# Gated cross-attention, then a top-2 mixture-of-experts feed-forward with fixed expert capacity

A Trainium2 kernel in raw Bass, and a series of changes to it. Each change is traced through the code, then its result is given.

The first block runs eight groups of four 128-token tiles through normalisation, attention over 77 context rows, the residual sum, a second normalisation and the router logits; `xg` and `xn2` are double-buffered, and a second block turns the logits into gather, scatter and gate tables. The expert block loops over 8 experts, each with ten row tiles (`ST`) and eight weight chunks (`NCH`) taken in four pairs. The sync engine loads weights and Pool gathers rows and scatter-adds results. The scalar and vector engines split operands into a rounded head and a rest, the tensor engine does three products per pair of operands, and the vector engine sums the chunks in `y`. Within a block, counting semaphores order the engines; in the printed code they are never lowered, so each wait names a running total.

## The inputs

The reference program's inputs, by name, type and shape:

~~~text
x: float32 [2, 2048, 512]
ctx_1024: float32 [2, 77, 512]
g_xattn: float32 [1]
g_ffn: float32 [1]
L0_xattn_Wq: float32 [512, 512]
L0_xattn_bq: float32 [512]
L0_xattn_Wk: float32 [512, 512]
L0_xattn_bk: float32 [512]
L0_xattn_Wv: float32 [512, 512]
L0_xattn_bv: float32 [512]
L0_ffn_router_gate: float32 [512, 8]
L0_ffn_gate_w: float32 [8, 512, 2048]
L0_ffn_up_w: float32 [8, 512, 2048]
L0_ffn_down_w: float32 [8, 2048, 512]
~~~

## The kernel

This version passes the check below. Parts that the changes do not touch are left out, as marked.

~~~python
import concourse.bass as bass
from concourse import mybir
from contextlib import ExitStack
f32 = mybir.dt.float32
f32r = mybir.dt.float32r
bf16 = mybir.dt.bfloat16
i32 = mybir.dt.int32
ALU = mybir.AluOpType
ACT = mybir.ActivationFunctionType
AX = mybir.AxisListType
P = 128
B, S, H = 2, 2048, 512
T = B * S
KV = 77
E = 8
TOPK = 2
I = 2048
CAP = int(1.25 * ((T * TOPK + E - 1) // E))
HC = H // P
NT = T // P
GT = 4
NG = NT // GT
ST = CAP // P
DROPPED = 1 << 20
EPS = 1e-5
IC = 256
NI = IC // P
NCH = I // IC
BLOCKS = [(0, 512), (512, 512), (1024, 256)]
UNITS = NI * len(BLOCKS)
XPREP = 3
def flamingo_layer(nc, x, ctx_in, g_xattn, g_ffn, Wq, bq, Wk, bk, Wv, bv, router, gate_w, up_w, down_w, out):
    xn2_rows = nc.dram_tensor("xn2_rows", (T, H), f32, kind="Internal").ap()
# ... lines 34 to 36 left out
    def row(v):
        return v.rearrange("(a n) -> a n", a=1)
    whole = ExitStack()
    with whole:
        def keeper(ctx):
            def sb(name, shape, dt=f32):
                return ctx.enter_context(nc.sbuf_tensor(name, shape, dt))
            def pb(name, shape, dt=f32):
                return ctx.enter_context(nc.psum_tensor(name, shape, dt))
            def sem(name):
                return ctx.enter_context(nc.semaphore(name))
            return sb, pb, sem
        sb, pb, sem = keeper(whole)
        waited = {name: sem(f"waited_{name}") for name in ("pool", "dve", "pe")}
        def wait_alone(eng, s, value):
            name = {nc.gpsimd.engine: "pool", nc.vector.engine: "dve", nc.tensor.engine: "pe"}[eng.engine]
            eng.wait_ge(s, value)
            eng.sem_inc(waited[name], 1)
        ident = sb("ident", [P, P])
        ffn_tanh = sb("ffn_tanh", [P, 1])
        gather_row = sb("gather_row", [P, E + 1, ST], i32)
        scatter_row = sb("scatter_row", [P, E, ST], i32)
        slot_gate = sb("slot_gate", [P, E, ST])
        w_raw = [[sb(f"w_raw{n}_{c}", [P, 1024]) for c in range(3)] for n in range(2)]
        w_loaded = [[sem(f"w_loaded{n}_{c}") for c in range(3)] for n in range(2)]
        def load_chunk(eng, e, c, n):
            for k, w in enumerate((gate_w, up_w)):
                src = w[bass.ds(e, 1), :, bass.ds(c * IC, IC)].rearrange("a (k p) i -> p (a k) i", p=P)
                eng.dma_start(w_raw[n][k][:, :].rearrange("p (k i) -> p k i", k=HC), src)\
                   .then_inc(w_loaded[n][k], 16)
            src = down_w[bass.ds(e, 1), bass.ds(c * IC, IC), :].rearrange("a (k p) h -> p (a k) h", p=P)
            eng.dma_start(w_raw[n][2][:, :].rearrange("p (k h) -> p k h", k=NI), src)\
               .then_inc(w_loaded[n][2], 16)
        routing = whole.enter_context(ExitStack())
        sb, pb, sem = keeper(routing)
        logits = pb("logits", [P, NT, 16])
        with ExitStack() as ctx:
# ... lines 74 to 102 left out
            KT = sb("KT", [P, HC, B * KV])
# ... lines 104 to 121 left out
            x_in = [sem(f"x_in{n}") for n in range(2)]
            stats_done, mv_done, rstd_done = sem("stats_done"), sem("mv_done"), sem("rstd_done")
            veps_done, veps2_done = sem("veps_done"), sem("veps2_done")
            stats2_done, mv2_done, rstd2_done = sem("stats2_done"), sem("mv2_done"), sem("rstd2_done")
            shift2_done = sem("shift2_done")
            xn_ready, xn_transposed, xnT_ready = sem("xn_ready"), sem("xn_transposed"), sem("xnT_ready")
# ... lines 128 to 132 left out
            x1_stored = [sem(f"x1_stored{n}") for n in range(2)]
            xn2_stored = [sem(f"xn2_stored{n}") for n in range(2)]
            block = ctx.enter_context(nc.Block())
            @block.sync
            def _(sp):
                sp.dma_start(ctx_s[:, :, :], ctx_in.rearrange("b k h -> k b h")).then_inc(small_in, 16)
                for n, v in enumerate((bq, bk, bv)):
                    sp.dma_start(bias_s[:, n, :], row(v)).then_inc(small_in, 16)
                sp.dma_start(g_s[:, 0:1], row(g_xattn).to_broadcast([P, 1])).then_inc(g_in, 16)
                sp.dma_start(g_s[:, 1:2], row(g_ffn).to_broadcast([P, 1])).then_inc(g_in, 16)
                sp.dma_start(xg[0][:, :, :], x_v[:, 0:GT, :]).then_inc(x_in[0], 16)
                sp.dma_start(Wk_s[:, :, :], Wk.rearrange("(k p) n -> p k n", p=P)).then_inc(k_in, 16)
                sp.dma_start(Wq_s[:, :, :], Wq.rearrange("(k p) n -> p k n", p=P)).then_inc(q_in, 16)
                sp.dma_start(Wv_s[:, :, :], Wv.rearrange("(k p) n -> p k n", p=P)).then_inc(v_in, 16)
                sp.dma_start(R_s[:, :, :], router.rearrange("(k p) n -> p k n", p=P)).then_inc(router_in, 16)
                sp.dma_start(xg[1][:, :, :], x_v[:, GT:2 * GT, :]).then_inc(x_in[1], 16)
                sp.dma_start(out[T:T + CAP, :].rearrange("(p a) h -> p (a h)", p=P),
                             x.rearrange("b s h -> (b s) h")[0:CAP, :].rearrange("(p a) h -> p (a h)", p=P))\
                  .then_inc(trash_filled, 16)
                with sp.Fori(1, NG // 2) as i:
                    for n in range(2):
                        sp.wait_ge(x1_stored[n], i * 16)
                        sp.wait_ge(xn2_ready, i * (2 * GT) + (n - 1) * GT)
                        sp.dma_start(xg[n][:, :, :], x_v[:, bass.ds(i * (2 * GT) + n * GT, GT), :])\
                          .then_inc(x_in[n], 16)
                for n in range(2):
                    load_chunk(sp, 0, n, n)
                sp.wait_ge(trash_filled, 16)
                for n in range(2):
                    sp.wait_ge(x1_stored[n], 16 * (NG // 2))
                    sp.wait_ge(xn2_stored[n], 16 * (NG // 2))
            @block.gpsimd
            def _(pool):
                pool.memset(ident[:, :], 0.0).then_inc(ident_zero, 1)
                pool.memset(half[:, :], -0.5).then_inc(half_ready, 1)
                pool.memset(ones[:, :], 1.0).then_inc(ones_ready, 1)
                pool.wait_ge(ident_zero, 1)
                pool.affine_select(out=ident[:, :], in_=ident[:, :], compare_op=ALU.not_equal, fill=1.0,
                                   base=0, pattern=[[-1, P]], channel_multiplier=1).then_inc(ident_ready, 1)
                pool.wait_ge(half_ready, 1)
                with pool.Fori(0, NG) as g:
                    wait_alone(pool, mv_done, g * GT + GT)
                    pool.tensor_scalar(veps[:, :], mv[:, :, 1], EPS, None, ALU.add).then_inc(veps_done, 1)
                    pool.wait_ge(veps_done, g + 1)
                    pool.tensor_tensor(rstd[:, :], veps[:, :], half[:, :], ALU.pow).then_inc(rstd_done, 1)
                    wait_alone(pool, mv2_done, g * GT + GT)
                    pool.tensor_scalar(veps2[:, :], mv2[:, :, 1], EPS, None, ALU.add).then_inc(veps2_done, 1)
                    pool.wait_ge(veps2_done, g + 1)
                    pool.tensor_tensor(rstd2[:, :], veps2[:, :], half[:, :], ALU.pow).then_inc(rstd2_done, 1)
                    pool.tensor_scalar(negmean2[:, :], mv2[:, :, 0], -1.0, None, ALU.mult).then_inc(rstd2_done, 1)
                    wait_alone(pool, rstd2_done, g * 2 + 2)
                    pool.tensor_tensor(shift2[:, :], negmean2[:, :], rstd2[:, :], ALU.mult).then_inc(shift2_done, 1)
            @block.vector
            def _(dve):
                dve.wait_ge(tanh_done, 1)
                nc.vector.tensor_scalar(v_scale[:, :], g_s[:, 0:1], float(H) ** -0.5, None, ALU.mult)\
                  .then_inc(v_scale_ready, 1)
                def group(i, n):
                    t0 = i * (2 * GT) + n * GT
                    g1 = i * 2 + n + 1
                    dve.wait_ge(x_in[n], i * 16 + 16)
                    for j in range(GT):
                        nc.vector.bn_stats(stats[:, j, :], xg[n][:, j, :]).then_inc(stats_done, 1)
                    for j in range(GT):
                        wait_alone(dve, stats_done, t0 + (j + 1))
                        nc.vector.bn_aggr(mv[:, j, :], stats[:, j, :]).then_inc(mv_done, 1)
                    dve.wait_ge(mv_done, t0 + GT)
                    dve.wait_ge(rstd_done, g1)
                    for j in range(GT):
                        nc.vector.tensor_scalar(xn[:, j, :], xg[n][:, j, :], mv[:, j, 0:1], rstd[:, j:j + 1],
                                                ALU.subtract, ALU.mult).then_inc(xn_ready, 1)
                    dve.wait_ge(scores_done, t0 + GT)
                    nc.vector.tensor_reduce(negmax[:, :], sc[n][:, :, 0:KV], AX.X, ALU.max, negate=True)\
                      .then_inc(negmax_done, 1)
                    dve.wait_ge(exp_done, t0 + GT)
                    nc.vector.reciprocal(rsum[:, :], esum[:, :]).then_inc(rsum_done, 1)
                    dve.wait_ge(rsum_done, g1)
                    for j in range(GT):
                        dve.wait_ge(attn_done, t0 + (j + 1))
                        nc.vector.scalar_tensor_tensor(xg[n][:, j, :], op[j % 2][:, :], rsum[:, j:j + 1],
                                                       xg[n][:, j, :], ALU.mult, ALU.add).then_inc(x1_done, 1)
                    for j in range(GT):
                        dve.wait_ge(x1_done, t0 + (j + 1))
                        nc.vector.bn_stats(stats2[:, j, :], xg[n][:, j, :]).then_inc(stats2_done, 1)
                    for j in range(GT):
                        wait_alone(dve, stats2_done, t0 + (j + 1))
                        nc.vector.bn_aggr(mv2[:, j, :], stats2[:, j, :]).then_inc(mv2_done, 1)
                with dve.Fori(0, NG // 2) as i:
                    for n in range(2):
                        group(i, n)
            @block.scalar
            def _(act):
                act.wait_ge(g_in, 32)
                nc.scalar.activation(g_s[:, 0:1], g_s[:, 0:1], ACT.Tanh).then_inc(tanh_done, 1)
                nc.scalar.activation(ffn_tanh[:, :], g_s[:, 1:2], ACT.Tanh)
                pre = [0]
                def evacuate(dst, src, scale=None):
                    pre[0] += 1
                    act.wait_ge(pre_pe, pre[0])
                    if scale is None:
                        nc.scalar.activation(dst, src, ACT.Copy).then_inc(pre_act, 1)
                    else:
                        nc.scalar.activation(dst, src, ACT.Copy, scale=scale).then_inc(pre_act, 1)
                for b in range(B):
                    evacuate(ctxT[:, :, b * KV:(b + 1) * KV], tp[b][:, :, 0:KV])
                evacuate(bqT[:, :], tp[0][:, 0, 0:HC])
                for d in range(HC):
                    evacuate(KT[:, d, :], tp[(d + 1) % 2][:, 0:2, :].rearrange("p a n -> p (a n)")[:, 0:B * KV])
                evacuate(bqK[:, :], tp[1][0:1, 0:2, :].rearrange("p a n -> p (a n)")[:, 0:B * KV])
                for d in range(HC):
                    evacuate(WqT[:, d, :], tp[d % 2][:, :, :].rearrange("p a n -> p (a n)"))
                for d in range(HC):
                    evacuate(A_s[:, d, :], tp[d % 2][:, 0:2, :].rearrange("p a n -> p (a n)")[:, 0:B * KV])
                act.wait_ge(v_scale_ready, 1)
                for b in range(B):
                    evacuate(V_s[:, b, :], tp[b][0:KV, :, :].rearrange("p a n -> p (a n)"), v_scale[0:KV, :])
                def group(i, n):
                    t0 = i * (2 * GT) + n * GT
                    g1 = i * 2 + n + 1
                    for j in range(GT):
                        act.wait_ge(xn_transposed, t0 + (j + 1))
                        nc.scalar.activation(xnT[:, j, :, :], tp[j % 2][:, :, :], ACT.Copy).then_inc(xnT_ready, 1)
                    act.wait_ge(negmax_done, g1)
                    for j in range(GT):
                        nc.scalar.activation(ex[:, j, :], sc[n][:, j, 0:KV], ACT.Exp, bias=negmax[:, j:j + 1],
                                             scale=1.0, accum_out=esum[:, j:j + 1]).then_inc(exp_done, 1)
                    act.wait_ge(ex_transposed, t0 + GT)
                    nc.scalar.activation(exT[:, :, :], ep[0:KV, :, :], ACT.Copy).then_inc(exT_ready, 1)
                    act.wait_ge(shift2_done, g1)
                    act.wait_ge(xn2_stored[n], i * 16)
                    for j in range(GT):
                        nc.scalar.activation(xn2[n][:, j, :], xg[n][:, j, :], ACT.Identity,
                                             bias=shift2[:, j:j + 1], scale=rstd2[:, j:j + 1]).then_inc(xn2_ready, 1)
                    act.wait_ge(x1_done, t0 + GT)
                    act.dma_start(out_v[:, bass.ds(t0, GT), :], xg[n][:, :, :]).then_inc(x1_stored[n], 16)
                    for j in range(GT):
                        act.wait_ge(xn2_transposed, t0 + (j + 1))
                        nc.scalar.activation(xn2T[:, j, :, :], tp[j % 2][:, :, :], ACT.Copy).then_inc(xn2T_ready, 1)
                    act.wait_ge(xn2_ready, t0 + GT)
                    act.dma_start(xn2_v[:, bass.ds(t0, GT), :], xn2[n][:, :, :]).then_inc(xn2_stored[n], 16)
                with act.Fori(0, NG // 2) as i:
                    for n in range(2):
                        group(i, n)
            @block.tensor
            def _(pe):
                pe.wait_ge(ident_ready, 1)
# ... lines 279 to 281 left out
                def bank_free(last_reader):
                    if last_reader > 0:
                        pe.wait_ge(pre_act, last_reader)
                def flat(n):
                    return tp[n][:, :, :].rearrange("p a n -> p (a n)")
                def ended(last):
                    last.then_inc(pre_pe, 1)
                    done[0] += 1
                for b in range(B):
                    for k in range(HC):
                        last = nc.tensor.transpose(tp[b][:, k, 0:KV], ctx_s[:, b, k * P:(k + 1) * P],
                                                   ident[0:KV, 0:KV])
                    ended(last)
# ... lines 295 to 333 left out
                def group(i, n):
                    t0 = i * (2 * GT) + n * GT
                    batch = i // (NG // 2 // B)
                    def transpose_xn(j):
                        pe.wait_ge(xn_ready, t0 + (j + 1))
                        if j >= 2:
                            pe.wait_ge(xnT_ready, t0 + (j - 1))
                        for k in range(HC):
                            last = nc.tensor.transpose(tp[j % 2][:, k, :], xn[:, j, k * P:(k + 1) * P], ident[:, :])
                        last.then_inc(xn_transposed, 1)
                    def scores(j):
                        pe.wait_ge(xnT_ready, t0 + (j + 1))
                        for k in range(HC):
                            nc.tensor.matmul(sc[n][:, j, 0:KV], xnT[:, j, k, :], A_s[:, k, bass.ds(batch * KV, KV)],
                                             start=(k == 0), stop=False)
                        nc.tensor.matmul(sc[n][:, j, 0:KV], ones[0:1, 0:P], bqK[0:1, bass.ds(batch * KV, KV)],
                                         start=False, stop=True).then_inc(scores_done, 1)
                    def transpose_exp(j):
                        pe.wait_ge(exp_done, t0 + (j + 1))
                        nc.tensor.transpose(ep[0:KV, j, :], ex[:, j, :], ident[:, :]).then_inc(ex_transposed, 1)
                    def attend(j):
                        pe.wait_ge(exT_ready, i * 2 + (n + 1))
                        if j >= 2:
                            pe.wait_ge(x1_done, t0 + (j - 1))
                        nc.tensor.matmul(op[j % 2][:, :], exT[:, j, :], V_s[:, bass.ds(batch, 1), :].rearrange("p a h -> p (a h)"),
                                         start=True, stop=True).then_inc(attn_done, 1)
                    def transpose_xn2(j):
                        pe.wait_ge(xn2_ready, t0 + (j + 1))
                        if j >= 2:
                            pe.wait_ge(xn2T_ready, t0 + (j - 1))
                        for k in range(HC):
                            last = nc.tensor.transpose(tp[j % 2][:, k, :], xn2[n][:, j, k * P:(k + 1) * P], ident[:, :])
                        last.then_inc(xn2_transposed, 1)
                    def route(j):
                        pe.wait_ge(xn2T_ready, t0 + (j + 1))
                        dst = logits[:, bass.ds(t0 + j, 1), 0:E].rearrange("p a e -> p (a e)")
                        for k in range(HC):
                            last = nc.tensor.matmul(dst, xn2T[:, j, k, :], R_s[:, k, :], start=(k == 0), stop=(k == HC - 1))
                        last.then_inc(logits_done, 1)
                    def staggered(first, second):
                        first(0)
                        first(1)
                        for j in range(GT):
                            second(j)
                            if j + 2 < GT:
                                first(j + 2)
# ... lines 380 to 388 left out
        with ExitStack() as ctx:
            sb, pb, sem = keeper(ctx)
            TE = [P, NT, E]
# ... lines 392 to 454 left out
            N_CONSTS = 11
            BITS = 30
            @block.gpsimd
            def _(pool):
                pool.memset(all_ones[:, :], 1.0).then_inc(consts, 1)
                pool.memset(before[:, :], 1.0).then_inc(consts, 1)
                pool.wait_ge(consts, 2)
                pool.affine_select(out=before[:, :], in_=before[:, :], compare_op=ALU.is_gt, fill=0.0,
                                   base=0, pattern=[[1, P]], channel_multiplier=-1).then_inc(consts, 1)
                pool.iota(order[:, :], [[-1, E]], base=E, channel_multiplier=0,
                          allow_small_or_imprecise_dtypes=True).then_inc(consts, 1)
                pool.iota(token[:, :], [[P, NT]], base=0, channel_multiplier=1,
                          allow_small_or_imprecise_dtypes=True).then_inc(consts, 1)
                pool.iota(slot_no[:, :], [[1, P]], base=0, channel_multiplier=0,
                          allow_small_or_imprecise_dtypes=True).then_inc(consts, 1)
                pool.iota(tile_edge[:, :], [[P, ST + 1]], base=0, channel_multiplier=0,
                          allow_small_or_imprecise_dtypes=True).then_inc(consts, 1)
                pool.iota(trash_row[:, :], [[P, ST]], base=T, channel_multiplier=1,
                          allow_small_or_imprecise_dtypes=True).then_inc(consts, 1)
                for n in range(2):
                    pool.memset(scan[n][:, :, 0:16], 0.0).then_inc(consts, 1)
                pool.memset(gather_row[:, E, :], 0).then_inc(consts, 1)
            @block.scalar
            def _(act):
                act.wait_ge(exp_in, 1)
                nc.scalar.activation(prob[:, :, :], shifted[:, :, :], ACT.Exp).then_inc(exp_out, 1)
            @block.vector
            def _(dve):
                chain = [0]
                def then(ins):
                    ins.then_inc(step, 1)
                    chain[0] += 1
                    dve.wait_ge(step, chain[0])
                def over_e(v):
                    return v.unsqueeze(2).to_broadcast(TE)
# ... lines 490 to 497 left out
                def top(values, best, hot_one):
                    then(nc.vector.tensor_reduce(best, values, AX.X, ALU.max))
                    then(nc.vector.tensor_tensor(tie[:, :, :], values, over_e(best), ALU.is_equal))
                    then(nc.vector.tensor_tensor(tie[:, :, :], tie[:, :, :], order[:, :].unsqueeze(1).to_broadcast(TE), ALU.mult))
                    then(nc.vector.tensor_reduce(pick[:, :], tie[:, :, :], AX.X, ALU.max))
                    then(nc.vector.tensor_tensor(hot_one, tie[:, :, :], over_e(pick[:, :]), ALU.is_equal))
# ... lines 504 to 515 left out
                def running(dst, src):
                    then(nc.vector.tensor_copy(scan[0][:, :, 16:], src))
                    for k in range(5):
                        a, b = scan[k % 2], scan[(k + 1) % 2]
                        then(nc.vector.tensor_tensor(b[:, :, 16:], a[:, :, 16:], a[:, :, 16 - (1 << k):16 + NT - (1 << k)], ALU.add))
                    then(nc.vector.tensor_tensor(dst, scan[1][:, :, 16:], src, ALU.subtract))
# ... lines 522 to 621 left out
            def _(pe):
                pe.wait_ge(consts, N_CONSTS)
                kept_v = kept[:, :, :].rearrange("p e t -> p (e t)")
                def count():
                    nc.tensor.matmul(totals[:, :, :].rearrange("p e t -> p (e t)"), all_ones[:, :], kept_v, start=True, stop=True)
                    return nc.tensor.matmul(within[:, :, :].rearrange("p e t -> p (e t)"), before[:, :], kept_v, start=True, stop=True)
                pe.wait_ge(kept_ready, 1)
                count().then_inc(counted, 1)
                pe.wait_ge(crowded_ready, 1)
                is_crowded = pe.value_load(crowded[0:1, 0:1], min_val=0, max_val=1)
                pe.nop()
                with pe.If(is_crowded == 1):
                    with pe.Fori(0, BITS + 3) as r:
                        pe.wait_ge(trial_ready, r + 1)
                        count().then_inc(trial_counted, 1)
                pe.nop()
                for e in range(E):
                    pe.wait_ge(hot_ready, 5 * (e + 1))
                    if e >= 2:
                        pe.wait_ge(table_read, e - 1)
                    for t in range(NT):
                        last = nc.tensor.matmul(table[e % 2][:, :, :].rearrange("p a c -> p (a c)"), hot[e % 2][:, t, :],
                                                facts[e % 2][:, t, :, :].rearrange("p a c -> p (a c)"),
                                                start=(t == 0), stop=(t == NT - 1))
                    last.then_inc(table_done, 1)
        routing.close()
        with ExitStack() as ctx:
# ... lines 649 to 656 left out
            xT_rs = [sb(f"xT_rs{n}", [P, HC, CAP], f32r) for n in range(2)]
            xrow = [sb(f"xrow{n}", [P, H]) for n in range(XPREP)]
            h_hd = sb("h_hd", [P, NI, CAP], f32r)
            h_rs = sb("h_rs", [P, NI, CAP], f32r)
# ... lines 661 to 663 left out
            gate_now = sb("gate_now", [P, ST])
            gather_now = sb("gather_now", [P, XPREP], i32)
            scatter_now = sb("scatter_now", [P, ST], i32)
            heads = (wg_hd, wu_hd, wd_hd)
# ... lines 668 to 672 left out
            w_head_done, w_split = sem("w_head_done"), sem("w_split")
            row_in = [sem(f"row_in{n}") for n in range(XPREP)]
            row_transposed, xT_head_done, xT_split = sem("row_transposed"), sem("xT_head_done"), sem("xT_split")
            gate_done, up_done = sem("gate_done"), sem("up_done")
            silu_done, hfull_done, h_head_done, h_split = sem("silu_done"), sem("hfull_done"), sem("h_head_done"), sem("h_split")
            down_done, y_added, y_gated, y_scattered = sem("down_done"), sem("y_added"), sem("y_gated"), sem("y_scattered")
            gate_copied, index_copied = sem("gate_copied"), sem("index_copied")
            block = ctx.enter_context(nc.Block())
            PAIRS = NCH // 2
            XE = PAIRS * XPREP
            def row_buffer(t):
                return (t - ST) % XPREP
            def row_count(t):
                return 16 * sum(row_buffer(u) == row_buffer(t) for u in range(t + 1))
            FIRST = [row_count(ST - XPREP + j) for j in range(XPREP)]
            def first_tile(k):
                return (k * 5) // 2
            UNIT = [(c0, w, it) for c0, w in BLOCKS for it in range(NI)]
            @block.sync
            def _(sp):
                with sp.Fori(1, PAIRS) as k:
                    for n in range(2):
                        sp.wait_ge(w_split, k * 6 + (n * 3 - 3))
                        load_chunk(sp, 0, k * 2 + n, n)
                with sp.Fori(1, E) as e:
                    with sp.Fori(0, PAIRS) as k:
                        for n in range(2):
                            sp.wait_ge(w_split, e * (PAIRS * 6) + k * 6 + (n * 3 - 3))
                            load_chunk(sp, e, k * 2 + n, n)
                sp.wait_ge(w_split, 3 * (E * NCH - 1))
                load_chunk(sp, E - 1, NCH - 1, 0)
            @block.gpsimd
            def _(pool):
                gather_flat = gather_row[:, :, :].rearrange("p e t -> p (e t)")
                scatter_flat = scatter_row[:, :, :].rearrange("p e t -> p (e t)")
                for t in range(ST):
                    if t >= XPREP:
                        pool.wait_ge(row_transposed, t - XPREP + 1)
                    pool.indirect_dma_start(xrow[row_buffer(t)][:, :], None, xn2_rows,
                                            bass.IndirectOffsetOnAxis(ap=gather_row[:, 0, t:t + 1], axis=0))\
                        .then_inc(row_in[row_buffer(t)], 16)
                with pool.Fori(0, E) as e:
                    with pool.Fori(0, PAIRS) as k:
                        for j in range(XPREP):
                            pool.wait_ge(row_transposed, e * XE + k * XPREP + (ST + j - XPREP + 1))
                            pool.tensor_copy(gather_now[:, j:j + 1],
                                             gather_flat[:, bass.ds(e * ST + first_tile(k) + (ST + j), 1)])\
                                .then_inc(index_copied, 1)
                            wait_alone(pool, index_copied, e * (XE + 1) + k * XPREP + (j + 1))
                            pool.indirect_dma_start(xrow[j][:, :], None, xn2_rows,
                                                    bass.IndirectOffsetOnAxis(ap=gather_now[:, j:j + 1], axis=0))\
                                .then_inc(row_in[j], 16)
                    pool.tensor_copy(scatter_now[:, :], scatter_flat[:, bass.ds(e * ST, ST)]).then_inc(index_copied, 1)
                    pool.wait_ge(index_copied, e * (XE + 1) + (XE + 1))
                    for t in range(ST):
                        wait_alone(pool, y_gated, e * ST + (t + 1))
                        pool.indirect_dma_start(out, bass.IndirectOffsetOnAxis(ap=scatter_now[:, t:t + 1], axis=0),
                                                y[:, t, :], None, compute_op=ALU.add).then_inc(y_scattered, 16)
                    pool.wait_ge(y_scattered, e * (ST * 16) + ST * 16)
            @block.scalar
            def _(act):
                def split_weights(n, c, loaded):
                    act.wait_ge(w_loaded[n][c], loaded)
                    nc.scalar.activation(heads[c][n][:, :, :].rearrange("p a b -> p (a b)"), w_raw[n][c][:, :],
                                         ACT.Copy).then_inc(w_head_done, 1)
                def head_of_rows(par, t, bank, number):
                    act.wait_ge(row_transposed, number)
                    nc.scalar.activation(xT_hd[par][:, :, bass.ds(t * P, P)], px[bank][:, :, :], ACT.Copy)\
                      .then_inc(xT_head_done, 1)
                for c in range(3):
                    split_weights(0, c, 16)
                for t in range(ST):
                    head_of_rows(0, t, t % 2, t + 1)
                with act.Fori(0, E // 2) as p:
                    for par in range(2):
                        e = p * 2 + par
                        with act.Fori(0, PAIRS) as k:
                            m = e * PAIRS + k
                            for w in range(2):
                                u0 = m * (2 * UNITS) + w * UNITS
                                for q, (c0, width, it) in enumerate(UNIT):
                                    b = q % 2
                                    act.wait_ge(gate_done, u0 + (q + 1))
                                    nc.scalar.activation(silu[b][:, 0:width], pg[b][:, 0:width], ACT.Silu)\
                                      .then_inc(silu_done, 1)
                                    act.wait_ge(hfull_done, u0 + (q + 1))
                                    nc.scalar.activation(h_hd[:, it, c0:c0 + width], hfull[b][:, 0:width], ACT.Copy)\
                                      .then_inc(h_head_done, 1)
                                    if q < 3:
                                        split_weights(1 - w, q, m * 16 + (16 + 16 * w))
                                    elif w == 0:
                                        head_of_rows(1 - par, first_tile(k) + (q - 3), (q - 3) % 2,
                                                     m * XPREP + (ST + q - 2))
                        nc.scalar.activation(gate_now[:, :], slot_gate[:, bass.ds(e, 1), :].rearrange("p a t -> p (a t)"),
                                             ACT.Copy).then_inc(gate_copied, 1)
                        act.wait_ge(gate_copied, e + 1)
                        for t in range(ST):
                            act.wait_ge(y_added, e * (NCH * ST) + ((NCH - 1) * ST + t + 1))
                            nc.scalar.activation(y[:, t, :], y[:, t, :], ACT.Copy, scale=gate_now[:, t:t + 1])\
                              .then_inc(y_gated, 1)
            @block.vector
            def _(dve):
                def rest_of_weights(n, c, number):
                    dve.wait_ge(w_head_done, number)
                    nc.vector.tensor_tensor(rests[c][n][:, :, :].rearrange("p a b -> p (a b)"), w_raw[n][c][:, :],
                                            heads[c][n][:, :, :].rearrange("p a b -> p (a b)").bitcast(f32),
                                            ALU.subtract).then_inc(w_split, 1)
                def rest_of_rows(par, t, bank, number):
                    dve.wait_ge(xT_head_done, number)
                    nc.vector.tensor_tensor(xT_rs[par][:, :, bass.ds(t * P, P)], px[bank][:, :, :],
                                            xT_hd[par][:, :, bass.ds(t * P, P)].bitcast(f32), ALU.subtract)\
                      .then_inc(xT_split, 1)
                for c in range(3):
                    rest_of_weights(0, c, c + 1)
                for t in range(ST):
                    rest_of_rows(0, t, t % 2, t + 1)
                with dve.Fori(0, E // 2) as p:
                    for par in range(2):
                        e = p * 2 + par
                        with dve.Fori(0, PAIRS) as k:
                            m = e * PAIRS + k
                            for w in range(2):
                                u0 = m * (2 * UNITS) + w * UNITS
                                y0 = m * (2 * ST) + w * ST
                                for q, (c0, width, it) in enumerate(UNIT):
                                    b = q % 2
                                    dve.wait_ge(up_done, u0 + (q + 1))
                                    dve.wait_ge(silu_done, u0 + (q + 1))
                                    nc.vector.tensor_tensor(hfull[b][:, 0:width], silu[b][:, 0:width], pu[b][:, 0:width],
                                                            ALU.mult).then_inc(hfull_done, 1)
                                    dve.wait_ge(h_head_done, u0 + (q + 1))
                                    nc.vector.tensor_tensor(h_rs[:, it, c0:c0 + width], hfull[b][:, 0:width],
                                                            h_hd[:, it, c0:c0 + width].bitcast(f32), ALU.subtract)\
                                      .then_inc(h_split, 1)
                                    if q < 3:
                                        rest_of_weights(1 - w, q, m * 6 + (3 * w + 4 + q))
                                    elif w == 0:
                                        rest_of_rows(1 - par, first_tile(k) + (q - 3), (q - 3) % 2,
                                                     m * XPREP + (ST + q - 2))
                                def add_up(t):
                                    dve.wait_ge(down_done, y0 + (t + 1))
                                    nc.vector.tensor_tensor(y[:, t, :], py[t % 2][:, :], y[:, t, :], ALU.add)\
                                      .then_inc(y_added, 1)
                                if w == 0:
                                    dve.nop()
                                    with dve.If(k == 0):
                                        dve.wait_ge(y_scattered, e * (ST * 16))
                                        for t in range(ST):
                                            dve.wait_ge(down_done, y0 + (t + 1))
                                            nc.vector.tensor_copy(y[:, t, :], py[t % 2][:, :]).then_inc(y_added, 1)
                                    with dve.Else():
                                        for t in range(ST):
                                            add_up(t)
                                    dve.nop()
                                else:
                                    for t in range(ST):
                                        add_up(t)
            @block.tensor
            def _(pe):
                def transpose_rows(j, bank):
                    for k in range(HC):
                        last = nc.tensor.transpose(px[bank][:, k, :], xrow[j][:, k * P:(k + 1) * P], ident[:, :])
                    last.then_inc(row_transposed, 1)
                def three_passes(dst, pairs):
                    last = None
                    for n, ((lhd, lrs), (rhd, rrs)) in enumerate(pairs):
                        nc.tensor.matmul(dst, lhd, rhd, start=(n == 0), stop=False)
                        nc.tensor.matmul(dst, lhd, rrs, start=False, stop=False)
                        last = nc.tensor.matmul(dst, lrs, rhd, start=False, stop=(n == len(pairs) - 1))
                    return last
                for t in range(ST):
                    pe.wait_ge(row_in[row_buffer(t)], row_count(t))
                    if t >= 2:
                        pe.wait_ge(xT_split, t - 1)
                    transpose_rows(row_buffer(t), t % 2)
                with pe.Fori(0, E // 2) as p:
                    for par in range(2):
                        e = p * 2 + par
                        wait_alone(pe, xT_split, e * XE + ST)
                        with pe.Fori(0, PAIRS) as k:
                            m = e * PAIRS + k
                            for w in range(2):
                                u0 = m * (2 * UNITS) + w * UNITS
                                y0 = m * (2 * ST) + w * ST
                                pe.wait_ge(w_split, m * 6 + (3 * w + 3))
                                for q, (c0, width, it) in enumerate(UNIT):
                                    b = q % 2
                                    if q >= 2:
                                        pe.wait_ge(hfull_done, u0 + (q - 1))
                                    ic = slice(it * P, (it + 1) * P)
                                    for (hd, rs), dst, s in (((wg_hd, wg_rs), pg, gate_done), ((wu_hd, wu_rs), pu, up_done)):
                                        three_passes(dst[b][:, 0:width],
                                                     [((hd[w][:, c, ic], rs[w][:, c, ic]),
                                                       (xT_hd[par][:, c, c0:c0 + width], xT_rs[par][:, c, c0:c0 + width]))
                                                      for c in range(HC)]).then_inc(s, 1)
                                    if w == 0 and q >= 3:
                                        j = q - 3
                                        pe.wait_ge(row_in[j], m * 16 + (FIRST[j] + 16))
                                        if j != 1:
                                            pe.wait_ge(xT_split, m * XPREP + (ST + j // 2))
                                        transpose_rows(j, j % 2)
                                for t in range(ST):
                                    if t * P in (c0 for c0, _ in BLOCKS):
                                        ready = [n for n, (c0, _) in enumerate(BLOCKS) if c0 == t * P][0]
                                        pe.wait_ge(h_split, u0 + (ready + 1) * NI)
                                    pe.wait_ge(y_added, y0 + (max(t - 1, 0)))
                                    sl = slice(t * P, (t + 1) * P)
                                    three_passes(py[t % 2][:, :],
                                                 [((h_hd[:, it, sl], h_rs[:, it, sl]), (wd_hd[w][:, it, :], wd_rs[w][:, it, :]))
                                                  for it in range(NI)]).then_inc(down_done, 1)
_INS = ['x', 'ctx_1024', 'g_xattn', 'g_ffn', 'L0_xattn_Wq', 'L0_xattn_bq', 'L0_xattn_Wk', 'L0_xattn_bk',
        'L0_xattn_Wv', 'L0_xattn_bv', 'L0_ffn_router_gate', 'L0_ffn_gate_w', 'L0_ffn_up_w', 'L0_ffn_down_w']
def kernel(**inputs):
# ... lines 886 to 891 left out
    for name in _INS:
        a = _np.ascontiguousarray(inputs[name])
        arrays[f"in_{name}_dram"] = a
        args.append(nc.dram_tensor(f"in_{name}_dram", a.shape, _mybir.dt.from_np(a.dtype), kind="ExternalInput").ap())
    args.append(nc.dram_tensor("out_dram", (T + CAP, H), _mybir.dt.float32, kind="ExternalOutput").ap())
# ... lines 897 to 900 left out
~~~

## The check

Each version is built for the chip and then run in the instruction-level simulator with its race detector on. The run must end, and the outputs must be finite and agree with the reference within bounds. A version can fail by a data race (a PSUM bank conflict among them), a semaphore race, a deadlock, NaN or inf, wrong values, a read of memory that it has not written, or a refusal by the build. The simulator fills memory that was never written with NaN and refuses most reads of bytes that still belong to an earlier tile.

## Change 1, to the kernel above

~~~diff
--- before.py
+++ after.py
@@ -171,16 +171,19 @@
                                    base=0, pattern=[[-1, P]], channel_multiplier=1).then_inc(ident_ready, 1)
                 pool.wait_ge(half_ready, 1)
                 with pool.Fori(0, NG) as g:
-                    wait_alone(pool, mv_done, g * GT + GT)
+                    pool.wait_ge(mv_done, g * GT + GT)
+                    pool.wait_ge(half_ready, 1)
                     pool.tensor_scalar(veps[:, :], mv[:, :, 1], EPS, None, ALU.add).then_inc(veps_done, 1)
                     pool.wait_ge(veps_done, g + 1)
                     pool.tensor_tensor(rstd[:, :], veps[:, :], half[:, :], ALU.pow).then_inc(rstd_done, 1)
-                    wait_alone(pool, mv2_done, g * GT + GT)
+                    pool.wait_ge(mv2_done, g * GT + GT)
+                    pool.wait_ge(half_ready, 1)
                     pool.tensor_scalar(veps2[:, :], mv2[:, :, 1], EPS, None, ALU.add).then_inc(veps2_done, 1)
                     pool.wait_ge(veps2_done, g + 1)
                     pool.tensor_tensor(rstd2[:, :], veps2[:, :], half[:, :], ALU.pow).then_inc(rstd2_done, 1)
                     pool.tensor_scalar(negmean2[:, :], mv2[:, :, 0], -1.0, None, ALU.mult).then_inc(rstd2_done, 1)
-                    wait_alone(pool, rstd2_done, g * 2 + 2)
+                    pool.wait_ge(rstd2_done, g * 2 + 2)
+                    pool.wait_ge(half_ready, 1)
                     pool.tensor_tensor(shift2[:, :], negmean2[:, :], rstd2[:, :], ALU.mult).then_inc(shift2_done, 1)
             @block.vector
             def _(dve):
@@ -194,7 +197,8 @@
                     for j in range(GT):
                         nc.vector.bn_stats(stats[:, j, :], xg[n][:, j, :]).then_inc(stats_done, 1)
                     for j in range(GT):
-                        wait_alone(dve, stats_done, t0 + (j + 1))
+                        dve.wait_ge(stats_done, t0 + (j + 1))
+                        dve.wait_ge(tanh_done, 1)
                         nc.vector.bn_aggr(mv[:, j, :], stats[:, j, :]).then_inc(mv_done, 1)
                     dve.wait_ge(mv_done, t0 + GT)
                     dve.wait_ge(rstd_done, g1)
@@ -215,7 +219,8 @@
                         dve.wait_ge(x1_done, t0 + (j + 1))
                         nc.vector.bn_stats(stats2[:, j, :], xg[n][:, j, :]).then_inc(stats2_done, 1)
                     for j in range(GT):
-                        wait_alone(dve, stats2_done, t0 + (j + 1))
+                        dve.wait_ge(stats2_done, t0 + (j + 1))
+                        dve.wait_ge(tanh_done, 1)
                         nc.vector.bn_aggr(mv2[:, j, :], stats2[:, j, :]).then_inc(mv2_done, 1)
                 with dve.Fori(0, NG // 2) as i:
                     for n in range(2):
@@ -718,14 +723,16 @@
                             pool.tensor_copy(gather_now[:, j:j + 1],
                                              gather_flat[:, bass.ds(e * ST + first_tile(k) + (ST + j), 1)])\
                                 .then_inc(index_copied, 1)
-                            wait_alone(pool, index_copied, e * (XE + 1) + k * XPREP + (j + 1))
+                            pool.wait_ge(index_copied, e * (XE + 1) + k * XPREP + (j + 1))
+                            pool.wait_ge(row_in[row_buffer(0)], 16)
                             pool.indirect_dma_start(xrow[j][:, :], None, xn2_rows,
                                                     bass.IndirectOffsetOnAxis(ap=gather_now[:, j:j + 1], axis=0))\
                                 .then_inc(row_in[j], 16)
                     pool.tensor_copy(scatter_now[:, :], scatter_flat[:, bass.ds(e * ST, ST)]).then_inc(index_copied, 1)
                     pool.wait_ge(index_copied, e * (XE + 1) + (XE + 1))
                     for t in range(ST):
-                        wait_alone(pool, y_gated, e * ST + (t + 1))
+                        pool.wait_ge(y_gated, e * ST + (t + 1))
+                        pool.wait_ge(row_in[row_buffer(0)], 16)
                         pool.indirect_dma_start(out, bass.IndirectOffsetOnAxis(ap=scatter_now[:, t:t + 1], axis=0),
                                                 y[:, t, :], None, compute_op=ALU.add).then_inc(y_scattered, 16)
                     pool.wait_ge(y_scattered, e * (ST * 16) + ST * 16)
@@ -848,7 +855,8 @@
                 with pe.Fori(0, E // 2) as p:
                     for par in range(2):
                         e = p * 2 + par
-                        wait_alone(pe, xT_split, e * XE + ST)
+                        pe.wait_ge(xT_split, e * XE + ST)
+                        pe.wait_ge(row_in[row_buffer(0)], 16)
                         with pe.Fori(0, PAIRS) as k:
                             m = e * PAIRS + k
                             for w in range(2):
~~~

The change replaces every wait_alone call by a plain wait_ge on the same semaphore and count, followed by a second wait_ge on half_ready, tanh_done or row_in[row_buffer(0)]. Two things are to be checked: whether each first wait still holds back the instruction that follows the pair, and whether row_in[row_buffer(0)] is certain to reach 16 without depending on an engine that waits for it.

In each pair both waits stand in one engine's stream ahead of the instruction they guard. The first keeps its old count: `mv_done` at `g * GT + GT` needs all four `bn_aggr` of the group, and `stats_done` at `t0 + (j + 1)` needs the matching `bn_stats`. The second wait adds a condition and removes none. Pool already awaited `half_ready` at 1 before its loop, and the vector engine opens with `dve.wait_ge(tanh_done, 1)`, so both are met by then. No printed line waits on `waited`, so its lost increments hold nobody.

`row_buffer(0)` is (0 - 10) % 3 = 2. The gather for t = 0 adds 16 to `row_in[2]` and is issued with no wait, since `t >= XPREP` is false. In Pool's loop the gather stands behind `row_transposed` at 8 or more, and the tensor engine's first transposition itself followed `row_in[2]` at 16. The scatter comes after those gathers, and the tensor engine's new wait follows its own prologue wait. Every such wait is already met, so no engine waits on itself.

Verdict: it passes the check.

Result: the version passed the check.

## Change 2, to the kernel above

~~~diff
--- before.py
+++ after.py
@@ -152,6 +152,7 @@
                 with sp.Fori(1, NG // 2) as i:
                     for n in range(2):
                         sp.wait_ge(x1_stored[n], i * 16)
+                        sp.wait_ge(xn2_stored[n], i * 16)
                         sp.wait_ge(xn2_ready, i * (2 * GT) + (n - 1) * GT)
                         sp.dma_start(xg[n][:, :, :], x_v[:, bass.ds(i * (2 * GT) + n * GT, GT), :])\
                           .then_inc(x_in[n], 16)
@@ -259,7 +260,6 @@
                     act.wait_ge(ex_transposed, t0 + GT)
                     nc.scalar.activation(exT[:, :, :], ep[0:KV, :, :], ACT.Copy).then_inc(exT_ready, 1)
                     act.wait_ge(shift2_done, g1)
-                    act.wait_ge(xn2_stored[n], i * 16)
                     for j in range(GT):
                         nc.scalar.activation(xn2[n][:, j, :], xg[n][:, j, :], ACT.Identity,
                                              bias=shift2[:, j:j + 1], scale=rstd2[:, j:j + 1]).then_inc(xn2_ready, 1)
@@ -677,6 +677,7 @@
             silu_done, hfull_done, h_head_done, h_split = sem("silu_done"), sem("hfull_done"), sem("h_head_done"), sem("h_split")
             down_done, y_added, y_gated, y_scattered = sem("down_done"), sem("y_added"), sem("y_gated"), sem("y_scattered")
             gate_copied, index_copied = sem("gate_copied"), sem("index_copied")
+            y_free = sem("y_free")
             block = ctx.enter_context(nc.Block())
             PAIRS = NCH // 2
             XE = PAIRS * XPREP
@@ -711,6 +712,7 @@
                     pool.indirect_dma_start(xrow[row_buffer(t)][:, :], None, xn2_rows,
                                             bass.IndirectOffsetOnAxis(ap=gather_row[:, 0, t:t + 1], axis=0))\
                         .then_inc(row_in[row_buffer(t)], 16)
+                pool.sem_inc(y_free, 1)
                 with pool.Fori(0, E) as e:
                     with pool.Fori(0, PAIRS) as k:
                         for j in range(XPREP):
@@ -729,6 +731,7 @@
                         pool.indirect_dma_start(out, bass.IndirectOffsetOnAxis(ap=scatter_now[:, t:t + 1], axis=0),
                                                 y[:, t, :], None, compute_op=ALU.add).then_inc(y_scattered, 16)
                     pool.wait_ge(y_scattered, e * (ST * 16) + ST * 16)
+                    pool.sem_inc(y_free, 1)
             @block.scalar
             def _(act):
                 def split_weights(n, c, loaded):
@@ -767,7 +770,7 @@
                                              ACT.Copy).then_inc(gate_copied, 1)
                         act.wait_ge(gate_copied, e + 1)
                         for t in range(ST):
-                            act.wait_ge(y_added, e * (NCH * ST) + ((NCH - 1) * ST + t + 1))
+                            act.wait_ge(y_added, e * (NCH * ST) + ((NCH - 1) * ST + t + 2))
                             nc.scalar.activation(y[:, t, :], y[:, t, :], ACT.Copy, scale=gate_now[:, t:t + 1])\
                               .then_inc(y_gated, 1)
             @block.vector
@@ -782,6 +785,7 @@
                     nc.vector.tensor_tensor(xT_rs[par][:, :, bass.ds(t * P, P)], px[bank][:, :, :],
                                             xT_hd[par][:, :, bass.ds(t * P, P)].bitcast(f32), ALU.subtract)\
                       .then_inc(xT_split, 1)
+                dve.sem_inc(y_added, 1)
                 for c in range(3):
                     rest_of_weights(0, c, c + 1)
                 for t in range(ST):
@@ -816,7 +820,7 @@
                                 if w == 0:
                                     dve.nop()
                                     with dve.If(k == 0):
-                                        dve.wait_ge(y_scattered, e * (ST * 16))
+                                        dve.wait_ge(y_free, e + 1)
                                         for t in range(ST):
                                             dve.wait_ge(down_done, y0 + (t + 1))
                                             nc.vector.tensor_copy(y[:, t, :], py[t % 2][:, :]).then_inc(y_added, 1)
@@ -875,7 +879,7 @@
                                     if t * P in (c0 for c0, _ in BLOCKS):
                                         ready = [n for n, (c0, _) in enumerate(BLOCKS) if c0 == t * P][0]
                                         pe.wait_ge(h_split, u0 + (ready + 1) * NI)
-                                    pe.wait_ge(y_added, y0 + (max(t - 1, 0)))
+                                    pe.wait_ge(y_added, y0 + max(t, 1))
                                     sl = slice(t * P, (t + 1) * P)
                                     three_passes(py[t % 2][:, :],
                                                  [((h_hd[:, it, sl], h_rs[:, it, sl]), (wd_hd[w][:, it, :], wd_rs[w][:, it, :]))
~~~

The change moves the xn2_stored wait from the scalar engine to the sync engine's xg load, gates the reuse of y by a new semaphore y_free, and starts y_added one higher with shifted waits. Two things are to be checked: whether each rewrite of xn2[n] still follows the end of its store, and whether y_free and y_added still order every access to y and py.

Each store of `xn2[n]` adds 16 to `xn2_stored[n]`, once per trip, so `i * 16` means the stores of trips 0 to i - 1 have landed. The sync engine awaits that before the load that takes `x_in[n]` to `i * 16 + 16`. The vector engine's statistics need that count; `x1_done`, `mv2_done` and Pool's `shift2_done` follow, and the scalar engine awaits `shift2_done` at `g1` before writing `xn2[n]`. The old store therefore ends before the rewrite, and the load needs only an earlier trip.

Pool adds 1 to `y_free` after ten gathers that need only prologue work, then 1 after each expert's full `y_scattered` wait. So `e + 1` means experts 0 to e - 1 are scattered. `y_added` now stands one above the number of sums: the scalar engine's `t + 2` still needs t + 1 sums of the last chunk, and `y0 + max(t, 1)` still needs y0 + max(t - 1, 0) sums. That covers the previous user of `py[t % 2]`: tile t - 2, or for t = 0 and 1 tile t + 8 of the chunk before.

Verdict: it passes the check.

Result: the version passed the check.

## Change 3, to the kernel above

~~~diff
--- before.py
+++ after.py
@@ -767,7 +767,7 @@
                                              ACT.Copy).then_inc(gate_copied, 1)
                         act.wait_ge(gate_copied, e + 1)
                         for t in range(ST):
-                            act.wait_ge(y_added, e * (NCH * ST) + ((NCH - 1) * ST + t + 1))
+                            act.wait_ge(y_added, e * (NCH * ST) + ((NCH - 1) * ST + t + 2))
                             nc.scalar.activation(y[:, t, :], y[:, t, :], ACT.Copy, scale=gate_now[:, t:t + 1])\
                               .then_inc(y_gated, 1)
             @block.vector
~~~

The change raises by one the y_added count that the scalar engine awaits before it scales y[:, t, :] by gate_now. Two things are to be checked: whether y_added can reach the count for t = ST - 1 before any step that itself needs that expert's y_gated, and whether for every smaller t the count is reached only after y[:, t, :] holds its full sum.

`y_added` is raised only by the vector engine, once per tile and chunk: 8 x 10 = 80 per expert. For e = 0 and t = 9 the scalar engine now awaits 0 + 70 + 9 + 2 = 81, which is the first `tensor_copy` of expert 1. Before that copy the vector engine must multiply expert 1's six units, and the first awaits `silu_done` at 48 + 1 = 49. Expert 0 supplies 48. The 49th Silu stands in the scalar engine's stream after the loop in which it is waiting for 81.

So the scalar engine needs the vector engine's 81st sum, and the vector engine needs the scalar engine's 49th Silu. Pool is left waiting for `y_gated` at 10, and the tensor engine, after two units of expert 1, waits for `hfull_done` at 49.

For t from 0 to 8 the counts are 72 to 80, all reached in the last chunk, and each comes one sum after `y[:, t, :]` is full. Only the tenth tile closes the circle, and the program stops there.

Verdict: it deadlocks.

Result: the version deadlocked.

~~~text
DeadlockException: Deadlock detected!
simulate(): machine quiescent with 43 timeline(s) still parked — deadlock:
  core 0 I-1913: parked on SemWait { wait: SyncWait { sync_type: semaphore, id: 184, ant_name: Some("y_gated"), wait_mode: sem_ge_reg, wait_value: None, wait_reg: Some("Pool_tmp_1910") }, receive_overhead_ns: 8 }
  core 0 I-2155: parked on SemWait { wait: SyncWait { sync_type: semaphore, id: 183, ant_name: Some("y_added"), wait_mode: sem_ge_reg, wait_value: None, wait_reg: Some("Activation_tmp_2152") }, receive_overhead_ns: 8 }
  core 0 I-2157: parked on DeviceAcquire { device: Engine { engine: Activation, component: WAIT_STAGE }, role: OTHER, parts: DeviceParts { mask: 65535, mode: 0 } }
[cut]
~~~

## Change 4, to the kernel above

~~~diff
--- before.py
+++ after.py
@@ -875,7 +875,7 @@
                                     if t * P in (c0 for c0, _ in BLOCKS):
                                         ready = [n for n, (c0, _) in enumerate(BLOCKS) if c0 == t * P][0]
                                         pe.wait_ge(h_split, u0 + (ready + 1) * NI)
-                                    pe.wait_ge(y_added, y0 + (max(t - 1, 0)))
+                                    pe.wait_ge(y_added, y0 + max(t, 1))
                                     sl = slice(t * P, (t + 1) * P)
                                     three_passes(py[t % 2][:, :],
                                                  [((h_hd[:, it, sl], h_rs[:, it, sl]), (wd_hd[w][:, it, :], wd_rs[w][:, it, :]))
~~~

The change raises the y_added count that the tensor engine awaits before each down projection from y0 + max(t - 1, 0) to y0 + max(t, 1). Two things are to be checked: whether y_added can reach y0 + 1 before the t = 0 product is issued, and whether for each later t the count implies that the vector engine has read the old contents of py[t % 2].

For the first chunk m = 0 and w = 0, so `y0` is 0, and at t = 0 the tensor engine awaits `y_added` at max(0, 1) = 1. Two printed lines raise `y_added`, both on the vector engine: the `tensor_copy` under `dve.If(k == 0)` and the sum in `add_up`. In this chunk the copy runs first. Its `y_scattered` wait is for 0 and passes, and it then awaits `down_done` at `y0 + (t + 1)` = 1. `down_done` is raised only by the down product that stands behind the new wait.

So the tensor engine needs one sum before its first down product, and the vector engine needs that product before its first sum. Both counts stay at 0. The scalar engine finishes the six units of this chunk and then waits for `gate_done` at 7, which the tensor engine would issue only later.

For t from 1 to 9 the count y0 + t covers all earlier chunks and the sums of tiles 0 to t - 1, hence the former content of `py[t % 2]`: tile t - 2, or for t = 1 the last tile of the chunk before. That order is sufficient, but the program never gets past t = 0.

Verdict: it deadlocks.

Result: the version deadlocked.

~~~text
DeadlockException: Deadlock detected!
simulate(): machine quiescent with 32 timeline(s) still parked — deadlock:
  core 0 I-2059: parked on SemWait { wait: SyncWait { sync_type: semaphore, id: 176, ant_name: Some("gate_done"), wait_mode: sem_ge_reg, wait_value: None, wait_reg: Some("Activation_tmp_2056") }, receive_overhead_ns: 8 }
  core 0 I-2061: parked on DeviceAcquire { device: Engine { engine: Activation, component: WAIT_STAGE }, role: OTHER, parts: DeviceParts { mask: 65535, mode: 0 } }
  core 0 I-2063: parked on DeviceAcquire { device: Engine { engine: Activation, component: WAIT_STAGE }, role: OTHER, parts: DeviceParts { mask: 65535, mode: 0 } }
[cut]
~~~

## Change 5, on top of change 2

~~~diff
--- before.py
+++ after.py
@@ -820,7 +820,7 @@
                                 if w == 0:
                                     dve.nop()
                                     with dve.If(k == 0):
-                                        dve.wait_ge(y_free, e + 1)
+                                        dve.wait_ge(y_scattered, e * (ST * 16))
                                         for t in range(ST):
                                             dve.wait_ge(down_done, y0 + (t + 1))
                                             nc.vector.tensor_copy(y[:, t, :], py[t % 2][:, :]).then_inc(y_added, 1)
~~~

The change makes the vector engine wait for y_scattered at e * (ST * 16), in place of y_free at e + 1, before it overwrites y for a new expert. Two things are to be checked: whether y_scattered at that count means that every scatter of the preceding expert has finished reading y, and whether the remaining increments of y_free can stand without a waiter.

Each expert issues ten scatters that add 16 each, 160 in all, so `e * (ST * 16)` is the full total of experts 0 to e - 1. Expert e's own scatters cannot fill that count early: Pool holds them for `y_gated`, and the scalar engine gates tile t only after `y_added` reaches e * 80 + 70 + t + 2, which lies beyond the first copy of expert e. The Trainium skill's page "DMA: Bandwidth & Descriptors" says only the full increment means all data has landed, and here every issued increment is required. Each scatter has then finished with `y`. For e = 0 the count is 0, and no scatter has read `y` yet.

Pool still raises `y_free` once after the prologue and once per expert, nine times in all. An increment does not hold Pool back, and no printed wait names `y_free` any more. Pool's own `y_scattered` wait at the end of each expert is unchanged, and `y_added`, with its start at 1, is untouched, so the waits on `py` keep their meaning.

Verdict: it passes the check.

Result: the version passed the check.
